# Rebalancing of the query-projection evacuation between the Scalar and Vector engines: a shorter handed-over group list, the latent block's high copy, and the window time budget

A Trainium2 kernel in raw Bass, reviewed for correctness before it was run.

## The reference

~~~python
import numpy as np
import jax
import jax.numpy as jnp
def _softmax(x, axis=-1):
    return jax.nn.softmax(x, axis=axis)
def _gelu(x):
    return jax.nn.gelu(x, approximate=True)
def _silu(x):
    return jax.nn.silu(x)
def _sigmoid(x):
    return jax.nn.sigmoid(x)
def _layernorm(x, axis=-1, eps=1e-05):
    m = jnp.mean(x, axis=axis, keepdims=True)
    v = jnp.var(x, axis=axis, keepdims=True)
    return (x - m) / jnp.sqrt(v + eps)
def _scatter_add(tgt, idx, src, axis=0):
    return tgt.at[idx].add(src)
def _segment_sum(src, seg, n):
    return jax.ops.segment_sum(src, seg, n)
kernel_name = 'mk_adaln_d1_jaxref_r8_47fcbb'
def setup_inputs(seed: int=0):
    np.random.seed(seed)
    _w = jnp.asarray
    def _L0_attn_setup():
        import math
        import jax, jax.numpy as jnp
        import numpy as np
        H = 32
        NOPE = 64
        ROPE = 64
        VD = 128
        QHD = NOPE + ROPE
        KVR = 32
        EPS = 1e-06
        def _yarn_cos_sin(seq_len, dim=ROPE, base=10000.0, factor=128.0, beta_fast=32.0, beta_slow=1.0, orig_max=1024, mscale=1.0, mscale_all_dim=1.0):
            def corr_dim(r):
                return dim * math.log(orig_max / (r * 2 * math.pi)) / (2 * math.log(base))
            low = max(math.floor(corr_dim(beta_fast)), 0)
            high = min(math.ceil(corr_dim(beta_slow)), dim - 1)
            hi = high + 0.001 if low == high else float(high)
            ramp = np.clip((np.arange(dim // 2, dtype=np.float32) - low) / (hi - low), 0.0, 1.0)
            inv_freq_mask = 1.0 - ramp
            freq_extra = 1.0 / base ** (np.arange(0, dim, 2, dtype=np.float32) / dim)
            freq_inter = freq_extra / factor
            inv_freq = freq_inter * (1.0 - inv_freq_mask) + freq_extra * inv_freq_mask
            t = np.arange(seq_len, dtype=np.float32)
            freqs = np.outer(t, inv_freq)
            emb = np.concatenate([freqs, freqs], axis=-1)
            def gm(s, m):
                return 1.0 if s <= 1 else 0.1 * m * math.log(s) + 1.0
            ms = gm(factor, mscale) / gm(factor, mscale_all_dim)
            return (jnp.asarray(np.cos(emb) * ms), jnp.asarray(np.sin(emb) * ms))
        def _rmsnorm(x, w, eps=EPS):
            var = jnp.mean(jnp.square(x), axis=-1, keepdims=True)
            return x * jax.lax.rsqrt(var + eps) * w
        def _deinterleave(x):
            d = x.shape[-1]
            x = x.reshape(*x.shape[:-1], d // 2, 2)
            return jnp.concatenate([x[..., 0], x[..., 1]], axis=-1)
        def _rotate_half(x):
            d = x.shape[-1] // 2
            return jnp.concatenate([-x[..., d:], x[..., :d]], axis=-1)
        def _apply_rope(x, cos, sin):
            return x * cos + _rotate_half(x) * sin
        key = jax.random.key(seed)
        ks = jax.random.split(key, 6)
        B, S, D = (1, 256, 512)
        std = 0.02
        return {'x': jax.random.normal(ks[0], (B, S, D), dtype=jnp.float32), 'wq_a': jax.random.normal(ks[1], (128, D), dtype=jnp.float32) * std, 'q_a_ln_w': jnp.ones((128,), dtype=jnp.float32), 'wq_b': jax.random.normal(ks[2], (H * QHD, 128), dtype=jnp.float32) * std, 'wkv_a': jax.random.normal(ks[3], (KVR + ROPE, D), dtype=jnp.float32) * std, 'kv_a_ln_w': jnp.ones((KVR,), dtype=jnp.float32), 'wkv_b': jax.random.normal(ks[4], (H * (NOPE + VD), KVR), dtype=jnp.float32) * std, 'wo': jax.random.normal(ks[5], (D, H * VD), dtype=jnp.float32) * std}
    _L0_attn_in = _L0_attn_setup()
    def _L0_ffn_setup():
        import jax, jax.numpy as jnp
        import numpy as np
        B, S, D, I = (4, 256, 512, 1376)
        def _dequant_matmul(x, w_int8, scale):
            w = w_int8.astype(x.dtype)
            return jnp.einsum('bsd,od->bso', x, w) * scale
        key = jax.random.key(seed)
        ks = jax.random.split(key, 7)
        x = jax.random.normal(ks[0], (B, S, D), dtype=jnp.float32)
        gate_w = jax.random.randint(ks[1], (I, D), -127, 128, dtype=jnp.int32)
        up_w = jax.random.randint(ks[2], (I, D), -127, 128, dtype=jnp.int32)
        down_w = jax.random.randint(ks[3], (D, I), -127, 128, dtype=jnp.int32)
        gate_s = jax.random.uniform(ks[4], (1,), dtype=jnp.float32) * 0.01 + 0.001
        up_s = jax.random.uniform(ks[5], (1,), dtype=jnp.float32) * 0.01 + 0.001
        down_s = jax.random.uniform(ks[6], (1,), dtype=jnp.float32) * 0.01 + 0.001
        return {'x': x, 'gate_w': gate_w, 'gate_s': gate_s, 'up_w': up_w, 'up_s': up_s, 'down_w': down_w, 'down_s': down_s}
    _L0_ffn_in = _L0_ffn_setup()
    _L0_c = _w((lambda *s: np.random.randn(*s).astype(np.float32) * 0.05)(1, 512))
    _L0_wmod = _w((lambda *s: np.random.randn(*s).astype(np.float32) * 0.05)(512, 6 * 512) * 512 ** (-0.5))
    _d = {'L0_attn_x': _L0_attn_in['x'], 'L0_attn_wq_a': _L0_attn_in['wq_a'], 'L0_attn_q_a_ln_w': _L0_attn_in['q_a_ln_w'], 'L0_attn_wq_b': _L0_attn_in['wq_b'], 'L0_attn_wkv_a': _L0_attn_in['wkv_a'], 'L0_attn_kv_a_ln_w': _L0_attn_in['kv_a_ln_w'], 'L0_attn_wkv_b': _L0_attn_in['wkv_b'], 'L0_attn_wo': _L0_attn_in['wo'], 'L0_ffn_gate_w': _L0_ffn_in['gate_w'], 'L0_ffn_gate_s': _L0_ffn_in['gate_s'], 'L0_ffn_up_w': _L0_ffn_in['up_w'], 'L0_ffn_up_s': _L0_ffn_in['up_s'], 'L0_ffn_down_w': _L0_ffn_in['down_w'], 'L0_ffn_down_s': _L0_ffn_in['down_s'], 'L0_c': _L0_c, 'L0_wmod': _L0_wmod}
    _x0 = _d['L0_attn_x']
    _d['L0_attn_x'] = jax.random.normal(jax.random.fold_in(jax.random.key(seed), 1), (1, 1024, 512), dtype=_x0.dtype)
    del _x0
    return _d
def reference(L0_attn_x, L0_attn_wq_a, L0_attn_q_a_ln_w, L0_attn_wq_b, L0_attn_wkv_a, L0_attn_kv_a_ln_w, L0_attn_wkv_b, L0_attn_wo, L0_ffn_gate_w, L0_ffn_gate_s, L0_ffn_up_w, L0_ffn_up_s, L0_ffn_down_w, L0_ffn_down_s, L0_c, L0_wmod):
    def _L0_attn_ref(x, wq_a, q_a_ln_w, wq_b, wkv_a, kv_a_ln_w, wkv_b, wo):
        import math
        import jax, jax.numpy as jnp
        import numpy as np
        H = 32
        NOPE = 64
        ROPE = 64
        VD = 128
        QHD = NOPE + ROPE
        KVR = 32
        EPS = 1e-06
        def _yarn_cos_sin(seq_len, dim=ROPE, base=10000.0, factor=128.0, beta_fast=32.0, beta_slow=1.0, orig_max=1024, mscale=1.0, mscale_all_dim=1.0):
            def corr_dim(r):
                return dim * math.log(orig_max / (r * 2 * math.pi)) / (2 * math.log(base))
            low = max(math.floor(corr_dim(beta_fast)), 0)
            high = min(math.ceil(corr_dim(beta_slow)), dim - 1)
            hi = high + 0.001 if low == high else float(high)
            ramp = np.clip((np.arange(dim // 2, dtype=np.float32) - low) / (hi - low), 0.0, 1.0)
            inv_freq_mask = 1.0 - ramp
            freq_extra = 1.0 / base ** (np.arange(0, dim, 2, dtype=np.float32) / dim)
            freq_inter = freq_extra / factor
            inv_freq = freq_inter * (1.0 - inv_freq_mask) + freq_extra * inv_freq_mask
            t = np.arange(seq_len, dtype=np.float32)
            freqs = np.outer(t, inv_freq)
            emb = np.concatenate([freqs, freqs], axis=-1)
            def gm(s, m):
                return 1.0 if s <= 1 else 0.1 * m * math.log(s) + 1.0
            ms = gm(factor, mscale) / gm(factor, mscale_all_dim)
            return (jnp.asarray(np.cos(emb) * ms), jnp.asarray(np.sin(emb) * ms))
        def _rmsnorm(x, w, eps=EPS):
            var = jnp.mean(jnp.square(x), axis=-1, keepdims=True)
            return x * jax.lax.rsqrt(var + eps) * w
        def _deinterleave(x):
            d = x.shape[-1]
            x = x.reshape(*x.shape[:-1], d // 2, 2)
            return jnp.concatenate([x[..., 0], x[..., 1]], axis=-1)
        def _rotate_half(x):
            d = x.shape[-1] // 2
            return jnp.concatenate([-x[..., d:], x[..., :d]], axis=-1)
        def _apply_rope(x, cos, sin):
            return x * cos + _rotate_half(x) * sin
        B, S, D = x.shape
        m = 0.1 * 1.0 * math.log(128.0) + 1.0
        softmax_scale = QHD ** (-0.5) * m * m
        q = _rmsnorm(x @ wq_a.T, q_a_ln_w) @ wq_b.T
        q = q.reshape(B, S, H, QHD)
        q_nope, q_pe = (q[..., :NOPE], q[..., NOPE:])
        ckv_kpe = x @ wkv_a.T
        ckv, k_pe = (ckv_kpe[..., :KVR], ckv_kpe[..., KVR:])
        kv = _rmsnorm(ckv, kv_a_ln_w) @ wkv_b.T
        kv = kv.reshape(B, S, H, NOPE + VD)
        k_nope, v = (kv[..., :NOPE], kv[..., NOPE:])
        cos, sin = _yarn_cos_sin(S)
        q_pe = _apply_rope(_deinterleave(q_pe), cos[None, :, None, :], sin[None, :, None, :])
        k_pe = _apply_rope(_deinterleave(k_pe), cos[None, :, :], sin[None, :, :])
        q_full = jnp.concatenate([q_nope, q_pe], axis=-1)
        k_full = jnp.concatenate([k_nope, jnp.broadcast_to(k_pe[:, :, None, :], (B, S, H, ROPE))], axis=-1)
        scores = jnp.einsum('bqhd,bkhd->bhqk', q_full, k_full) * softmax_scale
        causal = jnp.tril(jnp.ones((S, S), dtype=bool))
        scores = jnp.where(causal[None, None], scores, jnp.finfo(scores.dtype).min)
        attn = jax.nn.softmax(scores, axis=-1)
        out = jnp.einsum('bhqk,bkhd->bqhd', attn, v).reshape(B, S, H * VD)
        return out @ wo.T
    def _L0_ffn_ref(x, gate_w, gate_s, up_w, up_s, down_w, down_s):
        import jax, jax.numpy as jnp
        import numpy as np
        B, S, D, I = (4, 256, 512, 1376)
        def _dequant_matmul(x, w_int8, scale):
            w = w_int8.astype(x.dtype)
            return jnp.einsum('bsd,od->bso', x, w) * scale
        gate = jax.nn.silu(_dequant_matmul(x, gate_w, gate_s))
        up = _dequant_matmul(x, up_w, up_s)
        out = _dequant_matmul(gate * up, down_w, down_s)
        return out.astype(x.dtype)
    x = L0_attn_x
    mod = (_silu(L0_c) @ L0_wmod).reshape(L0_c.shape[0], 6, 1, -1)
    sa, ca, ga, sb, cb, gb = (mod[:, 0], mod[:, 1], mod[:, 2], mod[:, 3], mod[:, 4], mod[:, 5])
    ga = (2 * (ga >= 0) - 1) * jnp.maximum(jnp.abs(ga), 0.25)
    gb = (2 * (gb >= 0) - 1) * jnp.maximum(jnp.abs(gb), 0.25)
    h = _layernorm(x, axis=-1) * (1 + ca) + sa
    x = x + ga * _L0_attn_ref(h, L0_attn_wq_a, L0_attn_q_a_ln_w, L0_attn_wq_b, L0_attn_wkv_a, L0_attn_kv_a_ln_w, L0_attn_wkv_b, L0_attn_wo)
    h = _layernorm(x, axis=-1) * (1 + cb) + sb
    x = x + gb * _L0_ffn_ref(h, L0_ffn_gate_w, L0_ffn_gate_s, L0_ffn_up_w, L0_ffn_up_s, L0_ffn_down_w, L0_ffn_down_s)
    return x
_drawn_inputs = setup_inputs
def setup_inputs(seed=0):
    import zlib
    import numpy as np
    out = dict(_drawn_inputs(seed))
    spreads = {'L0_attn_q_a_ln_w': (1.0, 0.6), 'L0_attn_kv_a_ln_w': (1.0, 0.6)}
    factors = {'L0_attn_wq_a': 8.0,
     'L0_attn_wq_b': 8.0,
     'L0_attn_wkv_a': 8.0,
     'L0_attn_wkv_b': 8.0,
     'L0_attn_wo': 8.0}
    for name, (base, spread) in spreads.items():
        noise = np.random.default_rng([zlib.crc32(name.encode()), seed]).standard_normal(out[name].shape)
        drawn = base * np.exp(spread * noise) if base else spread * noise
        out[name] = jnp.asarray(drawn.astype(out[name].dtype))
    for name, factor in factors.items():
        out[name] = (out[name] * factor).astype(out[name].dtype)
    return out
~~~

## The kernel before

This version passed the check below.

Parts that the change does not touch are left out, as marked.

~~~python
import concourse.bass as bass
from concourse import mybir
from concourse.alu_op_type import AluOpType as ALU
from contextlib import ExitStack
import math
import numpy as np
F32 = mybir.dt.float32
F32R = mybir.dt.float32r
BF16 = mybir.dt.bfloat16
I32 = mybir.dt.int32
ACT = mybir.ActivationFunctionType
AX = mybir.AxisListType
P = 128
S, D, H = 1024, 512, 32
R, L, HALF = 128, 32, 32
NOPE, VD = 64, 128
I = 1376
G, HG = 8, 4
KR = 2 * HALF + L
KD = D // P
NS = S // P
QB = 512
NQB = S // QB
NC, IT = I // P, I % P
NCH = NC + 1
EPS_RMS, EPS_LN = 1e-6, 1e-5
FLOOR = 0.25
MASKED = -1e30
STEPS = [(qb, kt) for qb in range(NQB) for kt in range((qb + 1) * QB // P)]
NSTEP = len(STEPS)
ADDS = [s for s in range(NSTEP) if STEPS[s][1] > 0]
NADD = len(ADDS)
ROWS = R + KR + 2 * HALF
KV = R + 2 * HALF
MOD_ORDER = [1, 0, 4, 3, 2, 5]
def maxima_parts():
    parts = []
    for qt in range(NS):
        for lo in range(0, (qt + 1) * P, 512):
            w = min(512, (qt + 1) * P - lo)
            n = 512 // w
            parts += [(qt, lo, w, h, n) for h in range(0, HG, n)]
    return sorted(parts, key=lambda part: (part[0] >= NS // 2, part[3] + part[4]))
PARTS = maxima_parts()
HANDED = (1, 2)
def softmax_scale():
    m = 0.1 * math.log(128.0) + 1.0
    return (NOPE + 2 * HALF) ** -0.5 * m * m
def width(s):
    qb, kt = STEPS[s]
    return min(QB, (qb + 1) * QB - kt * P)
def units_of(s):
    return width(s) // P
def first_tile(s):
    return (STEPS[s][0] + 1) * QB // P - units_of(s)
EXPS = [(s, i, min(2, units_of(s) - i)) for s in range(NSTEP) for i in range(0, units_of(s), 2)]
NEXP = len(EXPS)
FIRST_EXP = [min(e for e in range(NEXP) if EXPS[e][0] == s) for s in range(NSTEP)]
LAST_EXP = [max(e for e in range(NEXP) if EXPS[e][0] == s) for s in range(NSTEP)]
DIAGONALS = [s for s in range(NSTEP) if first_tile(s) == STEPS[s][1]]
UNITS = [(s, i) for s in range(NSTEP) for i in range(units_of(s))]
NUNIT = len(UNITS)
VALUE_LAG, ADD_LAG = 3, 2
def due(n, lag):
    return [((n - lag) // NUNIT * -1, s) for s in range(NSTEP) if UNITS.index((s, units_of(s) - 1)) == (n - lag) % NUNIT]
VALUES = [due(n, VALUE_LAG) for n in range(NUNIT)]
SUMS = [due(n, ADD_LAG) for n in range(NUNIT)]
LATE_VALUES = [s for n in range(NUNIT) for ago, s in VALUES[n] if ago]
LATE_SUMS = [s for n in range(NUNIT) for ago, s in SUMS[n] if ago]
def blocks_of(qb):
    return (qb + 1) * QB // P
class Signals:
    def __init__(self, sem):
        self.c, self.small, self.rope, self.tables, self.wa = (
            sem("c_loaded"), sem("small_loaded"), sem("rope_loaded"), sem("tables_loaded"), sem("wa_loaded"))
        self.x = [sem(f"x_tile{st}") for st in range(NS)]
        self.wm = [sem(f"wmod{n}_loaded") for n in range(6)]
        self.w, self.xr, self.wv = sem("weights_loaded"), sem("x_reloaded"), sem("wv_loaded")
        self.wo = [sem("wo_even_loaded"), sem("wo_odd_loaded")]
        self.const, self.one, self.silu, self.scb = sem("constants"), sem("bias_row"), sem("silu_c"), sem("scb")
        self.lnq, self.bias = sem("lnq_scaled"), sem("projection_bias")
        self.m, self.mc = sem("mod_products"), sem("mod_copied")
        self.mv, self.sq, self.rs, self.xn = sem("moments"), sem("roots"), sem("rstd"), sem("x_normal")
        self.wah, self.wal = sem("wa_high"), sem("wa_low")
        self.tr, self.hi, self.lo = sem("h_turned"), sem("h_high"), sem("h_low")
        self.pj, self.ss, self.rt, self.inv = sem("projected"), sem("squares"), sem("rms_roots"), sem("rms_inverse")
        self.cr, self.kr, self.t2 = sem("latents_read"), sem("key_made"), sem("latents_turned")
        self.qh, self.ql = sem("latents_high"), sem("latents_low")
        self.wf, self.wh, self.wl = sem("w_folded"), sem("w_high"), sem("w_low")
        self.side, self.free = sem("side_filled"), [sem(f"side_bank{b}_free") for b in range(3)]
        self.rp = sem("rotary_products")
        self.re, self.th, self.lh, self.tl = sem("rotated"), sem("rot_high"), sem("latent_high"), sem("rot_low")
        self.q = [[sem(f"q_half{hf}_sent{h}") for h in range(HG)] for hf in range(2)]
        self.nm, self.nd = sem("maxima_joined"), sem("maxima_sent")
        self.mask = sem("masks")
        self.sc, self.p, self.pv = sem("scores"), sem("weights"), sem("values")
# ... lines 97 to 109 left out
class Memory:
    def __init__(self, nc):
# ... lines 112 to 133 left out
        self.Q = take("Q", [P, 2, 2, NQB, HG, QB], F32R)
        self.TQ = take("TQ", [P, 3, 2, S], F32R)
        wide = self.at
        self.wide = take("wide", [P, NC, S])
# ... lines 138 to 187 left out
        self.at = big
        self.AH = take("AH", [P, 2, G, P], F32R)
        self.AL = take("AL", [P, 2, G, P], F32R)
        self.Y = take("Y", [P, 2, D])
        self.xn2 = take("xn2", [P, 2, D])
        self.full2 = take("full2", [P, 2, KD, P])
        self.at = big
        self.DH = take("DH", [P, NCH, D], F32R)
        self.DL = take("DL", [P, NCH, D], F32R)
        self.at = rest
        self.Y2 = take("Y2", [P, 2, D])
        self.OT = take("OT", [P, 2, D])
        assert self.at <= late
        self.x1 = self.TQ[:, 0:2].bitcast(F32).rearrange("p b l (n d) -> p (b l n) d", d=D)
        self.wo_slot = self.TQ[:, 2].bitcast(F32)
        self.MH = self.Q[:, 0, 0].rearrange("p f h q -> p (f h) q")
        self.ML = self.Q[:, 0, 1].rearrange("p f h q -> p (f h) q")
        self.h2H, self.h2L = [self.Q[:, 1, hl].rearrange("p f h q -> p (f h q)").rearrange("p (k s) -> p k s", s=S)
                              for hl in range(2)]
        self.attn = self.wide[:, 0:G, :]
        self.SUM = [self.wide[:, G:G + 2, :].rearrange("p c (h q) -> p (c h) q", q=QB), self.PR[:, 2]]
        self.scb = self.wide[:, 1, 0:D].rearrange("p (k n) -> p k n", k=KD)
        late_mod = [self.wide[:, 2 + 2 * n:4 + 2 * n, :].rearrange("p c (k d) -> p (c k) d", d=D) for n in range(3)]
        self.wmod = [self.PR[:, 0], self.PR[:, 1], late_mod[2], late_mod[0], late_mod[0], late_mod[1]]
        self.WO = [self.RT[:], self.wo_slot.rearrange("p l (n d) -> p (l n) d", d=D)]
        self.WV = self.RE[:].rearrange("p a (g h l) -> p (a g) h l", h=HG, l=L)
        self.FH, self.FL = [self.Q[:, 0, hl].rearrange("p f h q -> p (f h q)")
                            .rearrange("p (b w k m) -> p b w k m", b=2, w=2, k=KD) for hl in range(2)]
        self.SG = self.wo_slot[:, 0, :]
        self.hid_rest = self.wo_slot[:, 1, :]
        self.HH, self.HL = [[self.hidden_part(hl, b) for b in range(2)] for hl in range(2)]
    def take(self, name, shape, dt=F32):
        size = 2 if dt == BF16 else 4
        for n in shape[1:]:
            size *= n
        offset = self.at
        self.at += (size + 31) // 32 * 32
        assert self.at <= 229344, name
        return self.nc.alloc_sbuf_tensor_at(name, shape, dt, offset=offset)
    def hidden_part(self, hl, b):
        whole = self.Q[:, b, hl].rearrange("p f h q -> p (f h q)")
        lo = whole.shape[1] // 2 if b == 0 else 0
        return whole[:, lo:lo + NCH * P].rearrange("p (c n) -> p c n", n=P)
    def key_parts(self, b):
        return self.key[:, b].rearrange("p (n c) -> p c n", c=3)
    def slot(self, s):
        qb, kt = STEPS[s]
        return self.SUM[qb] if kt == 0 else self.PR[:, ADDS.index(s) % 2]
    def out_of(self, g, qb):
        return self.attn[:, g, qb * QB:(qb + 1) * QB]
QUERY_PLACES = [(0.10, ("w", 0), 0.5), (0.105, ("w", 1), 0.15), (0.11, ("w", 2), 0.15), (0.26, ("even", 0), 1.2),
                (0.29, ("odd", 0), 1.2), (0.34, ("lat", 0), 0.7), (0.38, ("split", 0), 0.0),
                (0.47, ("even", 1), 1.2), (0.50, ("odd", 1), 1.2), (0.55, ("lat", 1), 0.7), (0.60, ("split", 1), 0.0)]
WINDOW_US = 57.0
SLACK = 0.04
def maxima_places(begin, end):
    cost = [0.14 + w * n / 960 for _, _, w, _, n in PARTS]
    places = [(begin + (end - begin) * sum(cost[:k]) / sum(cost), ("part", k), cost[k]) for k in range(len(PARTS))]
    return places + [(end + 0.02, ("join",), 0.1), (end + 0.07, ("rows",), 0.3)]
def group_places(g, places):
    return [(place, (name[0], g) + name[1:], 0.0 if name[0] in ("even", "odd") and g in HANDED else busy)
            for place, name, busy in places]
def window_table(w):
    places = []
    if w == G - 1:
        places += group_places(w, [(0.06 + 0.1 * m, ("fold", m), 1.3) for m in range(G)])
        places += group_places(w, [(0.3 + 0.3 * n, ("gate", n), 2.5) for n in range(2)])
    else:
        places += group_places(w + 1, maxima_places(0.04, 0.78))
        if w < G - 2:
            places += group_places(w + 2, QUERY_PLACES)
    if w == 0:
        places += [(0.55, ("modrow", 0, 0), 0.7), (0.65, ("modrow", 0, 1), 0.7), (0.72, ("mod", 0, 2), 0.2)]
    if w == 1:
        places.append((0.1, ("mod", w, 3), 0.2))
    if w > 0:
        places += [(0.15, ("den", w - 1, 1), 0.7), (0.16, ("inv", w - 1, 1), 0.8), (0.24, ("norm", w - 1, 1), 0.0)]
    places += [(0.42, ("den", w, 0), 0.7), (0.43, ("inv", w, 0), 0.8), (0.50, ("norm", w, 0), 0.0)]
    places.sort(key=lambda x: x[0])
    table = []
    free = 0.0
    for n in range(NUNIT):
        place = (n + 1) / NUNIT
        for ago, s in SUMS[n]:
            if s in ADDS:
                free = max(free, place) + (HG * width(s) / 960 + 0.07) / WINDOW_US
        names = []
        while places and (n == NUNIT - 1 or max(places[0][0], free - SLACK) <= place):
            _, name, busy = places.pop(0)
            names.append(name)
            free = max(free, place) + busy / WINDOW_US
        table.append(names)
    return table
TABLES = [window_table(w) for w in range(G)]
FIRST_FOLDS = [("w", 0, i) for i in range(3)]
FIRST_QUERIES = [[(kind, 0, hf) for kind in ("even", "odd", "lat", "split")] for hf in range(2)]
FIRST_MAXIMA = [key for _, key, _ in sorted(group_places(0, maxima_places(0.04, 0.84)) + group_places(1, QUERY_PLACES),
                                            key=lambda x: x[0])]
BANKED = ("w", "even", "odd", "lat", "part", "rows", "den", "fold", "mod", "modrow")
def side_turns():
    order = FIRST_FOLDS + FIRST_QUERIES[0] + FIRST_QUERIES[1] + FIRST_MAXIMA
    for w in range(G):
        for names in TABLES[w]:
            order += names
    order.append(("den", G - 1, 1))
    return {key: n for n, key in enumerate(key for key in order if key[0] in BANKED)}
TURN = side_turns()
DEN0 = {w: TURN[("den", w, 0)] for w in range(G)}
DEN1 = {w: TURN[("den", w, 1)] for w in range(G)}
def bank_of(turn):
    return 5 + turn % 3
def freed(key):
    return TURN[key] // 3 + 1
def sp_program(nc, t, out, M, S_):
# ... lines 302 to 312 left out
    def send_queries(g, hf):
# ... lines 314 to 317 left out
        for h in range(HG):
            sp.dma_start(M.Q[0:KR, g % 2, :, hf, h, :].bitcast(F32),
                         M.TQ[h * L:(h + 1) * L, :, :, cols].bitcast(F32)).then_inc(S_.q[hf][h], 16)
    def send_maxima(g):
        wait_free(sp, ("rows", g))
# ... lines 323 to 389 left out
def pe_program(nc, M, PS, S_):
# ... lines 391 to 418 left out
    def project_inputs(st):
# ... lines 420 to 425 left out
        for n, (h, w) in enumerate(((M.hH[:, st], M.WAH), (M.hL[st], M.WAH), (M.hH[:, st], M.WAL))):
            if n == 2:
                pe.wait_ge(S_.wal, 1)
            for k in range(KD):
                pe.matmul(PS[:, 2 + b, 0:ROWS], h[:, k, :], w[:, k, :], start=(n == 0 and k == 0), stop=False)
        pe.wait_ge(S_.one, 2)
        pe.wait_ge(S_.bias, 2)
# ... lines 433 to 443 left out
    def side_bank(turn):
        if turn >= 3:
            pe.wait_ge(S_.free[turn % 3], turn // 3)
        return PS[:, bank_of(turn), :]
    def fold_nope(g, i):
        bank = side_bank(TURN[("w", g, i)])
# ... lines 450 to 453 left out
    def project_queries(kind, g, hf):
        block = ("even", "odd", "lat").index(kind)
        cols = slice(hf * 512, hf * 512 + 512)
        bank = side_bank(TURN[(kind, g, hf)])
# ... lines 458 to 463 left out
    def maxima_part(g, k):
# ... lines 465 to 468 left out
        for i in range(n):
            pe.wait_ge(S_.q[qt // 4][h0 + i], 16 * (g + 1))
            ins = pe.matmul(bank[:, i * w:(i + 1) * w], M.Q[0:KR, g % 2, 0, qt // 4, h0 + i, qs],
                            M.KH[0:KR, lo:lo + w], start=(i == 0), stop=(i == n - 1 and not diagonal))
        if diagonal:
            corner = bank[:, 0:n * w].rearrange("p (h k) -> p h k", k=w)[:, :, w - P:]
# ... lines 475 to 493 left out
    def side(key):
        kind, g = key[0:2]
        if kind == "w":
            fold_nope(g, key[2])
        elif kind in ("even", "odd", "lat"):
            project_queries(kind, g, key[2])
        elif kind == "part":
            maxima_part(g, key[2])
        elif kind == "rows":
            maxima_rows(g)
        elif kind == "den":
            denominator(g, key[2])
        elif kind == "mod":
            mod_columns(key[2], side_bank(TURN[key])[:, 0:KD]).then_inc(S_.side, 1)
        elif kind == "modrow":
            mod_rows(key[2], side_bank(TURN[key])).then_inc(S_.side, 1)
        elif kind == "fold":
            fold_values(key[2])
    def scores(w, s, i):
        qb, kt = STEPS[s]
        e = FIRST_EXP[s] + i // 2
        turn = NEXP * w + e
        if i % 2 == 0 and turn >= 2:
            pe.wait_ge(S_.p, turn - 1)
        if s == 0 and i == 0:
            pe.wait_ge(S_.nd, 16 * (w + 1))
        ks = slice(kt * P, (kt + 1) * P)
        q0 = (first_tile(s) + i) * P - qb * QB
        qs = slice(q0, q0 + P)
        dst = PS[:, 2 * (turn % 2) + i % 2, :]
        diagonal = i == 0 and s in DIAGONALS
        pe.matmul(dst, M.KH[0:KR + 1, ks], M.Q[0:KR + 1, w % 2, 0, qb, :, qs], start=True, stop=False)
        pe.matmul(dst, M.KL[0:KR, ks], M.Q[0:KR, w % 2, 0, qb, :, qs], start=False, stop=False)
        ins = pe.matmul(dst, M.KH[0:KR, ks], M.Q[0:KR, w % 2, 1, qb, :, qs], start=False, stop=not diagonal)
        if diagonal:
            ins = pe.matmul(dst, M.maskb[:], M.identb[:].unsqueeze(1).broadcast_to([P, HG, P]), start=False, stop=True)
        if i + 1 == EXPS[e][1] + EXPS[e][2]:
            ins.then_inc(S_.sc, 1)
    def values(w, s):
        qb, kt = STEPS[s]
        wd = width(s)
        pe.wait_ge(S_.p, NEXP * w + LAST_EXP[s] + 1)
        if kt == 0 and 2 * w + qb > 0:
            pe.wait_ge(S_.o, 2 * w + qb)
        for h in range(HG):
# ... lines 539 to 579 left out
    def products(st):
# ... lines 581 to 584 left out
        for n, (a, w) in enumerate(((M.AH, M.MH), (M.AL, M.MH), (M.AH, M.ML))):
            for g in range(G):
                ins = pe.matmul(PS[:, b, :], a[:, b, g, :], w[:, g, :], start=(n == 0 and g == 0), stop=(n == 2 and g == G - 1))
        ins.then_inc(S_.y, 1)
    def turn_hidden(st):
# ... lines 590 to 602 left out
    def gate_up(ch):
# ... lines 604 to 607 left out
        for w, hf in ((0, 0), (1, 0), (0, 1), (1, 1)) if ch == 0 else ((0, 0), (0, 1), (1, 0), (1, 1)):
            if ch == 0 and w == 0:
                pe.wait_ge(S_.lo2, NS // 2 * (hf + 1))
            for n, (a, h) in enumerate(((M.FH, M.h2H), (M.FL, M.h2H), (M.FH, M.h2L))):
                for k in range(KD):
                    ins = pe.matmul(PS[0:m, 4 * b + 2 * w + hf, :], a[:, b, w, k, 0:m],
                                    h[:, k, hf * 512:(hf + 1) * 512],
                                    start=(n == 0 and k == 0), stop=(n == 2 and k == KD - 1))
            if hf == 1:
                ins.then_inc((S_.fg, S_.fu)[w], 1)
            if ch == 0 and (w, hf) == (0, 0):
                turn_hidden(NS - 1)
    def down(st):
# ... lines 621 to 623 left out
        for rest, chunks in ((0, range(NC)), (1, (NC,))):
            pe.wait_ge(S_.hl, 2 * st + 1 + rest)
            k = IT if rest else P
            for n, (a, w) in enumerate(((M.HH, M.DH), (M.HL, M.DH), (M.HH, M.DL))):
                for ch in chunks:
                    ins = pe.matmul(PS[:, b, :], a[b][0:k, ch, :], w[0:k, ch, :],
                                    start=(n == 0 and ch == 0), stop=(n == 2 and rest == 1))
        ins.then_inc(S_.y2, 1)
    for ch in range(NCH):
# ... lines 633 to 637 left out
def act_program(nc, t, M, PS, S_):
    act = nc.scalar
    act.wait_ge(S_.const, 5)
    act.wait_ge(S_.c, 16)
    act.activation(M.silu_c[:], M.cT[:], ACT.Silu).then_inc(S_.silu, 1)
    def root(st):
        act.wait_ge(S_.mv, 2 * st + 2)
        act.activation(M.rstd[:, st:st + 1], M.mv[:, st, 1:2], ACT.Sqrt, bias=M.eps[:, 1:2]).then_inc(S_.sq, 1)
    def weights_modulated():
        act.wait_ge(S_.wa, 16)
        act.wait_ge(S_.mc, 2)
        for k in range(KD):
            ins = act.activation(M.WAH[:, k, :], M.WA[:, k, :], ACT.Copy, scale=M.mod_col[:, 0, k:k + 1])
        ins.then_inc(S_.wah, 1)
    def normalise_input(st):
        act.wait_ge(S_.rs, 2 * st + 2)
        act.activation(M.x[:, st, :], M.x[:, st, :], ACT.Identity, scale=M.rstd[:, st:st + 1],
                       bias=M.shift[:, st:st + 1]).then_inc(S_.xn, 1)
    def h_high(st):
        act.wait_ge(S_.tr, st + 1)
        act.activation(M.hH[:, st].rearrange("p k n -> p (k n)"), PS[:, st % 2, :], ACT.Copy).then_inc(S_.hi, 1)
    def roots(st):
        b = st % 2
        bank = PS[:, 2 + b, :]
        act.wait_ge(S_.pj, st + 1)
        if st >= 2:
            act.wait_ge(S_.cr, st - 1)
        act.activation(M.squares[:, b, 0:R], bank[:, 0:R], ACT.Square, scale=R ** -0.5,
                       accum_out=M.ms[:, b, 0:1]).then_inc(S_.ss, 1)
        act.activation(M.squares[:, b, R:], bank[:, KV:KV + L], ACT.Square, scale=L ** -0.5,
                       accum_out=M.ms[:, b, 1:2]).then_inc(S_.ss, 1)
        act.wait_ge(S_.ss, 2 * st + 2)
        act.activation(M.rms[:, b, :], M.ms[:, b, :], ACT.Sqrt, bias=M.eps[:, 0:1]).then_inc(S_.rt, 1)
    def latents_high(st):
        b = st % 2
        cols = slice(st * P, (st + 1) * P)
        half = PS[:, 4, :]
        act.wait_ge(S_.t2, st + 1)
        act.activation(M.QNH[:, cols], half[:, 0:P], ACT.Copy)
        act.activation(M.KH[0:KR, cols], half[0:KR, P:2 * P], ACT.Copy).then_inc(S_.qh, 1)
    def weights_high(g):
        act.wait_ge(S_.wf, g + 1)
        for i in range(3):
            act.wait_ge(S_.free[TURN[("w", g, i)] % 3], freed(("w", g, i)))
        act.activation(M.WH[:], M.WF[:], ACT.Copy).then_inc(S_.wh, 1)
    def queries_copied(kind, g, hf):
        turn = TURN[(kind, g, hf)]
        act.wait_ge(S_.side, turn + 1)
        act.wait_ge(S_.re, 2 * (2 * g + hf))
        act.activation(M.RT[:, ("even", "odd").index(kind), :], PS[:, bank_of(turn), :], ACT.Copy).then_inc(
            S_.free[turn % 3], 1)
    def latent_high(g, hf):
        turn = TURN[("lat", g, hf)]
        cols = slice(hf * 512, hf * 512 + 512)
        if g > 0:
            for h in range(HG):
                act.wait_ge(S_.q[hf][h], 16 * g)
        act.wait_ge(S_.side, turn + 1)
        act.activation(M.TQ[:, 2, 0, cols], PS[:, bank_of(turn), :], ACT.Copy).then_inc(S_.lh, 1)
    def split_high(g, hf):
        cols = slice(hf * 512, hf * 512 + 512)
        if g > 0:
            for h in range(HG):
                act.wait_ge(S_.q[hf][h], 16 * g)
        act.wait_ge(S_.re, 2 * (2 * g + hf) + 2)
        act.activation(M.TQ[:, 0:2, 0, cols], M.RE[:], ACT.Copy).then_inc(S_.th, 1)
    def side(key):
        if key[0] == "w" and key[2] == 2:
            weights_high(key[1])
        elif key[0] in ("even", "odd") and key[1] in HANDED:
            queries_copied(key[0], key[1], key[2])
        elif key[0] == "lat":
            latent_high(key[1], key[2])
        elif key[0] == "split":
            split_high(key[1], key[2])
    def exponentials(w, e):
        s, i, n = EXPS[e]
        qb, kt = STEPS[s]
        turn = NEXP * w + e
        act.wait_ge(S_.sc, turn + 1)
        if i == 0 and kt == 0:
            if w > 0:
                act.wait_ge(S_.side, (DEN0, DEN1)[qb][w - 1] + 1)
        elif i == 0:
            j = ADDS.index(s)
            before = NSTEP * w + ADDS[j - 2] - (NSTEP if j < 2 else 0)
            if before > 0:
                act.wait_ge(S_.pv, before + 1)
                act.wait_ge(S_.ad, NADD * w + j - 1)
        banks = PS[:, 2 * (turn % 2):2 * (turn % 2) + n, :].rearrange("p u (h q) -> p u h q", q=P)
        tiles = M.slot(s)[:, :, i * P:(i + n) * P].rearrange("p h (u q) -> p u h q", q=P)
        act.activation(tiles, banks, ACT.Exp).then_inc(S_.p, 1)
    def empty(w, qb):
        act.wait_ge(S_.pv, NSTEP * w + (4 if qb == 0 else NSTEP))
        act.activation(M.out_of(w, qb), PS[:, 4, :], ACT.Copy).then_inc(S_.o, 1)
    root(0)
    for st in range(NS + 1):
        if st + 1 < NS:
            root(st + 1)
        if st < NS:
            normalise_input(st)
        if st > 0:
            h_high(st - 1)
    weights_modulated()
    for st in range(NS + 2):
        if st < NS:
            roots(st)
        if 0 <= st - 2 < NS:
            latents_high(st - 2)
        if st == 1:
            for key in FIRST_FOLDS:
                side(key)
        if st == NS - 2:
            for key in FIRST_QUERIES[0][:3]:
                side(key)
        if st == NS - 1:
            side(FIRST_QUERIES[0][3])
    for key in FIRST_QUERIES[1] + FIRST_MAXIMA:
        side(key)
    for w in range(G):
        for n, (s, i) in enumerate(UNITS):
            e = FIRST_EXP[s] + i // 2
            if i + 1 == EXPS[e][1] + EXPS[e][2]:
                exponentials(w, e)
            for ago, before in VALUES[n]:
                if ago <= w and before in (3, NSTEP - 1):
                    empty(w - ago, STEPS[before][0])
            for name in TABLES[w][n]:
# ... lines 766 to 811 left out
    def hidden_high(st, rest):
        b = st % 2
        if not rest:
            if st >= 2:
                act.wait_ge(S_.y2, st - 1)
# ... lines 817 to 842 left out
def dve_program(nc, M, PS, S_):
# ... lines 844 to 881 left out
        dve.tensor_tensor(M.rot[:, b, 0, :], bank[:, R:KV], M.rope_k[:, st, 0, :], ALU.mult)
        dve.tensor_tensor(M.rot[:, b, 1, :], bank[:, KV + L:ROWS], M.rope_k[:, st, 1, :], ALU.mult)
        dve.wait_ge(S_.inv, st + 1)
        dve.tensor_scalar(M.qn[:, b, :], bank[:, 0:R], M.rms[:, b, 0:1], None, ALU.mult)
        dve.scalar_tensor_tensor(out=M.key_parts(b)[:, 2], in0=bank[:, KV:KV + L], scalar=M.rms[:, b, 1:2],
                                 in1=M.lnkv[:], op0=ALU.mult, op1=ALU.mult).then_inc(S_.cr, 1)
    def latents_low(st):
        b = st % 2
        cols = slice(st * P, (st + 1) * P)
        half = PS[:, 4, :]
        dve.wait_ge(S_.qh, st + 1)
        dve.tensor_tensor(M.QNL[:, cols], half[:, 0:P], M.QNH[:, cols].bitcast(F32), ALU.subtract)
        dve.tensor_tensor(M.KL[0:KR, cols], half[0:KR, P:2 * P], M.KH[0:KR, cols].bitcast(F32),
                          ALU.subtract).then_inc(S_.ql, 1)
    def weights_folded(g, i):
        turn = TURN[("w", g, i)]
        h0, h1 = ((0, 2), (2, 3), (3, 4))[i]
        if i == 0:
            dve.wait_ge(S_.w, 48 * (g + 1))
            if g == 0:
                dve.wait_ge(S_.lnq, 1)
            if g > 0:
                dve.wait_ge(S_.wl, g)
            dve.tensor_scalar(M.WF[:, 0:2 * P], M.WP[:], M.lnq[:], None, ALU.mult).then_inc(S_.wf, 1)
        dve.wait_ge(S_.side, turn + 1)
        dve.tensor_scalar(M.WF[:, 2 * P + h0 * L:2 * P + h1 * L], PS[:, bank_of(turn), h0 * L:h1 * L], M.lnq[:], None,
                          ALU.mult).then_inc(S_.free[turn % 3], 1)
    def even(g, hf):
        turn = TURN[("even", g, hf)]
        cols = slice(hf * 512, hf * 512 + 512)
        half = 2 * g + hf
        dve.wait_ge(S_.side, turn + 1)
        if half > 0:
            dve.wait_ge(S_.re, 2 * half)
        dve.tensor_tensor(M.RT[:, 0, :], PS[:, bank_of(turn), :], M.cos[:, cols], ALU.mult)
        dve.tensor_tensor(M.RT[:, 3, :], PS[:, bank_of(turn), :], M.sin[:, cols], ALU.mult).then_inc(S_.free[turn % 3], 1)
    def odd(g, hf):
        turn = TURN[("odd", g, hf)]
        cols = slice(hf * 512, hf * 512 + 512)
        dve.wait_ge(S_.side, turn + 1)
        dve.tensor_tensor(M.RT[:, 1, :], PS[:, bank_of(turn), :], M.sin[:, cols], ALU.mult)
        dve.tensor_tensor(M.RT[:, 2, :], PS[:, bank_of(turn), :], M.cos[:, cols], ALU.mult).then_inc(S_.free[turn % 3], 1)
        if (g, hf) == (0, 1):
            for kind in ("even", "odd"):
                dve.wait_ge(S_.free[TURN[(kind, g, hf)] % 3], freed((kind, g, hf)))
            dve.wait_ge(S_.tl, 1)
            dve.tensor_tensor(M.RE[:, 0, :], M.RT[:, 0, :], M.RT[:, 1, :], ALU.subtract).then_inc(S_.re, 1)
            dve.tensor_tensor(M.RE[:, 1, :], M.RT[:, 2, :], M.RT[:, 3, :], ALU.add).then_inc(S_.re, 1)
    def latent(g, hf):
        turn = TURN[("lat", g, hf)]
        cols = slice(hf * 512, hf * 512 + 512)
        dve.wait_ge(S_.lh, 2 * g + hf + 1)
        dve.tensor_tensor(M.TQ[:, 2, 1, cols], PS[:, bank_of(turn), :], M.TQ[:, 2, 0, cols].bitcast(F32),
                          ALU.subtract).then_inc(S_.free[turn % 3], 1)
    def split_low_first(hf):
        cols = slice(hf * 512, hf * 512 + 512)
        dve.wait_ge(S_.free[TURN[("lat", 0, hf)] % 3], freed(("lat", 0, hf)))
        dve.wait_ge(S_.th, hf + 1)
        dve.tensor_tensor(M.TQ[:, 0:2, 1, cols], M.RE[:], M.TQ[:, 0:2, 0, cols].bitcast(F32),
                          ALU.subtract).then_inc(S_.tl, 1)
    def part_reduced(g, k):
        qt, lo, w, h0, n = PARTS[k]
        turn = TURN[("part", g, k)]
        dst = M.NMb[:, h0:h0 + n, qt % 4] if lo > 0 else M.NMa[:, qt // 4, h0:h0 + n, qt % 4]
        dve.wait_ge(S_.side, turn + 1)
        dve.tensor_reduce(dst, PS[:, bank_of(turn), 0:n * w].rearrange("p (h k) -> p h k", k=w), axis=AX.X, op=ALU.max,
                          negate=True).then_inc(S_.free[turn % 3], 1)
    def join(g):
        for k in (len(PARTS) - 3, len(PARTS) - 2, len(PARTS) - 1):
            dve.wait_ge(S_.free[TURN[("part", g, k)] % 3], freed(("part", g, k)))
        dve.tensor_tensor(M.NMa[:, 1], M.NMa[:, 1], M.NMb[:], ALU.min).then_inc(S_.nm, 1)
    def rows_copied(g):
        turn = TURN[("rows", g)]
        dve.wait_ge(S_.side, turn + 1)
        if g > 0:
            dve.wait_ge(S_.nd, 16 * g)
        dve.tensor_copy(M.NM[:], PS[0:HG * NS, bank_of(turn), 0:P]).then_inc(S_.free[turn % 3], 1)
    def mod_copied(key):
        turn = TURN[key]
        dve.wait_ge(S_.side, turn + 1)
        dve.tensor_scalar(M.mod_col[:, key[2], :], PS[:, bank_of(turn), 0:KD], 1.0 if key[2] % 2 == 0 else 0.0, None,
                          ALU.add).then_inc(S_.free[turn % 3], 1)
    def gate_copied(key):
        turn = TURN[key]
        dve.wait_ge(S_.side, turn + 1)
        dve.tensor_copy((M.gate_a, M.gate_b)[key[2]][:], PS[:, bank_of(turn), :]).then_inc(S_.free[turn % 3], 1)
    def sums_copied(w, qb):
        turn = (DEN0, DEN1)[qb][w]
        dve.wait_ge(S_.side, turn + 1)
        if 2 * w + qb > 0:
            dve.wait_ge(S_.no, 2 * w + qb)
        dve.transpose(M.RD[:], PS[:, bank_of(turn), :]).then_inc(S_.free[turn % 3], 1)
    def invert(w, qb):
        half = 2 * w + qb
        dve.wait_ge(S_.free[(DEN0, DEN1)[qb][w] % 3], freed(("den", w, qb)))
        dve.reciprocal(M.inverse[:], M.RD[:].rearrange("p (n l) -> p n l", l=L)[:, :, 0]).then_inc(S_.rd, 1)
        dve.wait_ge(S_.rd, 2 * half + 1)
        dve.transpose(M.RD[:].rearrange("p (n l) -> p n l", l=L),
                      M.inverse[:].unsqueeze(2).broadcast_to([P, QB // L, L])).then_inc(S_.rd, 1)
    def fold_copied(m):
        turn = TURN[("fold", G - 1, m)]
        dve.wait_ge(S_.side, turn + 1)
        if m == 0:
            dve.wait_ge(S_.sc, NEXP * (G - 1))
        dve.tensor_copy(M.MH[:, m, :], PS[:, bank_of(turn), :]).then_inc(S_.mh, 1)
        dve.wait_ge(S_.mh, m + 1)
        dve.tensor_tensor(M.ML[:, m, :], PS[:, bank_of(turn), :], M.MH[:, m, :].bitcast(F32),
                          ALU.subtract).then_inc(S_.free[turn % 3], 1)
    def floor_gate(n):
# ... lines 991 to 999 left out
    def side(key):
        kind, g = key[0:2]
        if kind == "w":
            weights_folded(g, key[2])
        elif kind == "even" and g not in HANDED:
            even(g, key[2])
        elif kind == "odd" and g not in HANDED:
            odd(g, key[2])
        elif kind == "lat":
            latent(g, key[2])
        elif kind == "split" and (g, key[2]) == (0, 1):
            split_low_first(key[2])
        elif kind == "part":
            part_reduced(g, key[2])
        elif kind == "join":
            join(g)
        elif kind == "rows":
            rows_copied(g)
        elif kind == "mod":
            mod_copied(key)
        elif kind == "modrow":
            gate_copied(key)
        elif kind == "den":
            sums_copied(g, key[2])
        elif kind == "inv":
            invert(g, key[2])
        elif kind == "fold":
            fold_copied(key[2])
        elif kind == "gate":
            floor_gate(key[2])
    def add(w, s):
# ... lines 1031 to 1077 left out
    for w in range(G):
        for n in range(NUNIT):
            for ago, s in SUMS[n]:
                if ago <= w and s in ADDS:
                    add(w - ago, s)
            for name in TABLES[w][n]:
# ... lines 1084 to 1141 left out
    def hidden_low(st, rest):
        b = st % 2
        dve.wait_ge(S_.hh, 2 * st + 1 + rest)
        if not rest:
            dve.tensor_tensor(M.HL[b][:, 0:NC, :], M.wide[:, :, st * P:(st + 1) * P], M.HH[b][:, 0:NC, :].bitcast(F32),
                              ALU.subtract).then_inc(S_.hl, 1)
# ... lines 1148 to 1176 left out
def pool_program(nc, M, S_):
# ... lines 1178 to 1207 left out
    def rotate(g, hf):
        half = 2 * g + hf
        for kind in ("even", "odd"):
            pool.wait_ge(S_.free[TURN[(kind, g, hf)] % 3], freed((kind, g, hf)))
        pool.wait_ge(S_.tl, half)
        pool.tensor_tensor(M.RE[:, 0, :], M.RT[:, 0, :], M.RT[:, 1, :], ALU.subtract).then_inc(S_.re, 1)
        pool.tensor_tensor(M.RE[:, 1, :], M.RT[:, 2, :], M.RT[:, 3, :], ALU.add).then_inc(S_.re, 1)
    def rotate_even(g, hf):
        cols = slice(hf * 512, hf * 512 + 512)
        half = 2 * (g - 1) + hf
        pool.wait_ge(S_.free[TURN[("even", g, hf)] % 3], freed(("even", g, hf)))
        pool.tensor_tensor(M.RT[:, 3, :], M.RT[:, 0, :], M.sin[:, cols], ALU.mult).then_inc(S_.rp, 1)
        pool.wait_ge(S_.rp, 4 * half + 1)
        pool.tensor_tensor(M.RT[:, 0, :], M.RT[:, 0, :], M.cos[:, cols], ALU.mult).then_inc(S_.rp, 1)
    def rotate_odd(g, hf):
        cols = slice(hf * 512, hf * 512 + 512)
        half = 2 * (g - 1) + hf
        pool.wait_ge(S_.free[TURN[("odd", g, hf)] % 3], freed(("odd", g, hf)))
        pool.tensor_tensor(M.RT[:, 2, :], M.RT[:, 1, :], M.cos[:, cols], ALU.mult).then_inc(S_.rp, 1)
        pool.wait_ge(S_.rp, 4 * half + 3)
# ... lines 1228 to 1232 left out
    def split_low(g, hf):
        cols = slice(hf * 512, hf * 512 + 512)
        pool.wait_ge(S_.free[TURN[("lat", g, hf)] % 3], freed(("lat", g, hf)))
        pool.wait_ge(S_.th, 2 * g + hf + 1)
        pool.tensor_tensor(M.TQ[:, 0:2, 1, cols], M.RE[:], M.TQ[:, 0:2, 0, cols].bitcast(F32),
                           ALU.subtract).then_inc(S_.tl, 1)
    def normalise(w, qb):
# ... lines 1240 to 1242 left out
    def side(key):
        kind, g = key[0:2]
        if kind == "w" and key[2] == 2:
            weights_low(g)
        elif kind == "even" and g in HANDED:
            rotate_even(g, key[2])
        elif kind == "odd" and g in HANDED:
            rotate_odd(g, key[2])
        elif kind == "odd" and (g, key[2]) != (0, 1):
            rotate(g, key[2])
        elif kind == "split" and (g, key[2]) != (0, 1):
            split_low(g, key[2])
        elif kind == "norm":
            normalise(g, key[2])
    for st in range(NS):
# ... lines 1258 to 1293 left out
def build(nc, t, out):
    with ExitStack() as top:
        S_ = Signals(lambda name: top.enter_context(nc.semaphore(name)))
        PS = top.enter_context(nc.psum_tensor("PS", [P, 8, 512], F32))
        M = Memory(nc)
# ... lines 1299 to 1316 left out
def kernel(**inputs):
# ... lines 1318 to 1327 left out
    t = {
# ... lines 1329 to 1333 left out
        "lnkv": np.tile(a["L0_attn_kv_a_ln_w"], (P, 1)),
        "ffn_s": np.tile(np.concatenate([a["L0_ffn_gate_s"], a["L0_ffn_up_s"], a["L0_ffn_down_s"]]), (P, 1)),
        "cos": np.tile(cosT, (4, 1)),
        "sin": np.tile(sinT, (4, 1)),
# ... lines 1338 to 1350 left out
    for name, v in t.items():
        v = np.ascontiguousarray(v)
        arrays["in_" + name] = v
        aps[name] = nc.dram_tensor("in_" + name, v.shape, mybir.dt.from_np(v.dtype), kind="ExternalInput").ap()
    out = nc.dram_tensor("out_0", (S, D), F32, kind="ExternalOutput").ap()
# ... lines 1356 to 1359 left out
~~~

## The change

The change moves work off the Scalar engine, which paces the attention windows with its exponentials. Group 2's rotary blocks go back to the Vector engine. The high half of the latent query block is now rounded into `TQ` by a Vector `tensor_copy` for every group except group 1, just before the Vector engine subtracts it from the same bank to form the low half. The time budget of `lat` in `QUERY_PLACES` grows from 0.7 to 1.3 to cover two Vector passes.

~~~diff
--- before.py
+++ after.py
@@ -41,9 +41,9 @@
             n = 512 // w
             parts += [(qt, lo, w, h, n) for h in range(0, HG, n)]
     return sorted(parts, key=lambda part: (part[0] >= NS // 2, part[3] + part[4]))
 PARTS = maxima_parts()
-HANDED = (1, 2)
+HANDED = (1,)
 def softmax_scale():
     m = 0.1 * math.log(128.0) + 1.0
     return (NOPE + 2 * HALF) ** -0.5 * m * m
 def width(s):
@@ -235,10 +235,10 @@
         return self.SUM[qb] if kt == 0 else self.PR[:, ADDS.index(s) % 2]
     def out_of(self, g, qb):
         return self.attn[:, g, qb * QB:(qb + 1) * QB]
 QUERY_PLACES = [(0.10, ("w", 0), 0.5), (0.105, ("w", 1), 0.15), (0.11, ("w", 2), 0.15), (0.26, ("even", 0), 1.2),
-                (0.29, ("odd", 0), 1.2), (0.34, ("lat", 0), 0.7), (0.38, ("split", 0), 0.0),
-                (0.47, ("even", 1), 1.2), (0.50, ("odd", 1), 1.2), (0.55, ("lat", 1), 0.7), (0.60, ("split", 1), 0.0)]
+                (0.29, ("odd", 0), 1.2), (0.34, ("lat", 0), 1.3), (0.38, ("split", 0), 0.0),
+                (0.47, ("even", 1), 1.2), (0.50, ("odd", 1), 1.2), (0.55, ("lat", 1), 1.3), (0.60, ("split", 1), 0.0)]
 WINDOW_US = 57.0
 SLACK = 0.04
 def maxima_places(begin, end):
     cost = [0.14 + w * n / 960 for _, _, w, _, n in PARTS]
@@ -688,11 +688,10 @@
             S_.free[turn % 3], 1)
     def latent_high(g, hf):
         turn = TURN[("lat", g, hf)]
         cols = slice(hf * 512, hf * 512 + 512)
-        if g > 0:
-            for h in range(HG):
-                act.wait_ge(S_.q[hf][h], 16 * g)
+        for h in range(HG):
+            act.wait_ge(S_.q[hf][h], 16 * g)
         act.wait_ge(S_.side, turn + 1)
         act.activation(M.TQ[:, 2, 0, cols], PS[:, bank_of(turn), :], ACT.Copy).then_inc(S_.lh, 1)
     def split_high(g, hf):
         cols = slice(hf * 512, hf * 512 + 512)
@@ -705,9 +704,9 @@
         if key[0] == "w" and key[2] == 2:
             weights_high(key[1])
         elif key[0] in ("even", "odd") and key[1] in HANDED:
             queries_copied(key[0], key[1], key[2])
-        elif key[0] == "lat":
+        elif key[0] == "lat" and key[1] in HANDED:
             latent_high(key[1], key[2])
         elif key[0] == "split":
             split_high(key[1], key[2])
     def exponentials(w, e):
@@ -929,8 +928,13 @@
             dve.tensor_tensor(M.RE[:, 1, :], M.RT[:, 2, :], M.RT[:, 3, :], ALU.add).then_inc(S_.re, 1)
     def latent(g, hf):
         turn = TURN[("lat", g, hf)]
         cols = slice(hf * 512, hf * 512 + 512)
+        if g not in HANDED:
+            if g > 0:
+                for h in range(HG):
+                    dve.wait_ge(S_.q[hf][h], 16 * g)
+            dve.tensor_copy(M.TQ[:, 2, 0, cols], PS[:, bank_of(turn), :]).then_inc(S_.lh, 1)
         dve.wait_ge(S_.lh, 2 * g + hf + 1)
         dve.tensor_tensor(M.TQ[:, 2, 1, cols], PS[:, bank_of(turn), :], M.TQ[:, 2, 0, cols].bitcast(F32),
                           ALU.subtract).then_inc(S_.free[turn % 3], 1)
     def split_low_first(hf):
~~~

## The check

The check is the build for the chip, then a run in the instruction-level simulator with its race detector on. The run must end, and the outputs must be finite and agree with the reference within bounds. The ways it can end:

A. it passes
B. a data race: two accesses to the same memory (SBUF, PSUM or DRAM) that nothing orders, a PSUM bank conflict among them
C. a semaphore race: a wait that different increments can meet, or an increment or clear that is not ordered with a wait and can change what the wait sees
D. deadlock or hang: instructions wait on each other for ever, whether the build finds the cycle, the simulator stops, or the run times out
E. NaN or inf turns up in an output or on the way
F. wrong values: finite, but they differ from the reference by more than the check allows
G. a read of memory that was never written or still holds another tile's data, or an access out of bounds
H. the build refuses the kernel: no space, an operand or instruction that the hardware rules do not allow, or a check of the builder such as low-precision accumulation
I. the chip stops the program with an error

## The review, before the run

**Side bank of `lat`, PE write then Vector read (highest risk).**
- PE fills `PS[:, bank_of(turn), :]` in `project_queries`, and the consumers' signal for a filled bank is `S_.side` reaching `turn + 1`. Every other first reader of a side bank shown waits for it, among them `even`, `odd`, `weights_folded`, `part_reduced`, `rows_copied`, `sums_copied`, `fold_copied`.
- `latent` never carried that wait. It was covered through ACT: `latent_high` does `act.wait_ge(S_.side, turn + 1)` and then increments `S_.lh`, and `latent` waits on `S_.lh`.
- In the new branch, `if g not in HANDED`, the Vector engine issues `dve.tensor_copy(M.TQ[:, 2, 0, cols], PS[:, bank_of(turn), :])` itself. Only the `S_.q` waits precede it, and for `g == 0` nothing does. The later `dve.wait_ge(S_.lh, 2 * g + hf + 1)` is met by this same copy, so it says nothing about PE.

**Can another wait cover it?**
- Group 0, half 0: the fold turns are 0, 1, 2, then even is 3, odd 4, lat 5, in bank 7. The last side wait inside the query sequence is `odd`'s `S_.side >= 5`. The lat matmuls are announced by `S_.side` 6, which is not awaited.
- Half 1: even, odd, lat are turns 6, 7, 8. `odd(0, 1)` adds waits on its own `free` increments and on `S_.tl >= 1`. That chain reaches back to half 0 and not to turn 8, whose announcement is 9.
- Groups 2 to 7: `S_.q[hf][h] >= 16 * g` proves that group g-1's queries were sent. This protects `TQ` and says nothing about PE's new bank contents.
- In the windows, `add` follows older weights (`ADD_LAG` is 2), and earlier side keys have smaller turns. Neither covers the current lat turn.
- Vector work on `odd` may often give PE time to finish, but no semaphore orders the two accesses. An early arrival would also put a PE write and a Vector read on one bank and quadrant, which the Trainium skill's PSUM page describes as a collision.

**`S_.lh` counts.** Group 0 adds 1 and 2 from the Vector engine, group 1 adds 3 and 4 from ACT, and groups 2 to 7 add 5 to 16 from the Vector engine. ACT's group 1 copy waits for a side turn that PE reaches only after later reuse of group 0's lat banks, which needs their `free` increments. The two producers are therefore ordered.

**`TQ` reuse.** The four `q` waits moved with the copy, and they precede both the copy and the subtract. The subtract follows its own copy through `S_.lh`, as a same-engine read after write needs. This is safe.

**`free` counts.** There is still one increment per lat turn, on the subtract. The total is right. The increment inherits the missing order with PE.

**Group 2's rotary path.** `HANDED` is tested on ACT, Vector and Pool alike. Group 2 now uses `even`, `odd` and `rotate`, with `even` waiting `S_.re >= 2 * half`. Pool's `rp` numbering, `2 * (g - 1) + hf`, is right with only group 1 handed. This is safe.

**The unconditional wait in `latent_high`.** It is reached only for `g == 1`, so it waits for 16. This is safe.

**Window tables.** All engines derive them from the same `QUERY_PLACES`, so a longer `lat` changes placement consistently. No new waiting cycle is visible: the sends of group g-1's queries wait only for work placed ahead of the window that holds group g's `lat`.

**Dtypes and numerics.** A Vector `tensor_copy` from fp32 PSUM into an F32R tile is already used for `M.MH`. The high-and-low split stays consistent because the subtract reads back the stored high part.

The place that deserves the least trust is the new `dve.tensor_copy` in `latent`, which reads a bank with no wait on PE.

A 4%, B 88%, C 2%, D 1%, E 1%, F 1%, G 2%, H 1%, I 0%.

Forecast: B.

## The result

The version failed with a data race.

~~~text
PsumBankConflict: PSUM bank conflict (core 0): DVE READ(PS) and the earlier PE WRITE(PS) both use PSUM bank 7, partitions 0-31, and nothing orders them: the earlier instruction is PE instruction #189 and engine DVE is only synchronized with PE instructions through #186. Two engines may not access one 2048-byte PSUM bank within the same 32-partition quadrant at the same time, reads included and whether or not their bytes overlap (here partitions 0-127 on PE and 0-127 on DVE): the bank is one single-ported RAM per partition and the hardware does not arbitrate. On trn2 the NEFF runs to completion and NRT reports TRAINIUM_NC_ERROR_TYPE_PSUM_COLLISION (NRT_EXEC_COMPLETED_WITH_ERR, code 1004), a colliding read can return corrupted data and a colliding Activation or DVE write is mostly dropped; measured for every pairing of a PE write, an Activation read or write and a DVE read or write in one block, clean across quadrants and across banks. Order the two with a semaphore wait, or put them on different banks. (neuron-cc's scheduler fences such pairs, in a pass concourse does not run; Tile serializes the accesses to each PSUM bank.)
Prior Instruction I-3743 :  PE Matmult out=[dt.float32@PS_set+3584:[[4096, 128], [1, 512]]] in=[dt.float32r@QNL_72_set:[[1024, 128], [1, 512]], dt.float32r@WH_84_set+256:[[384, 128], [1, 128]]] start_tensor_calc=False stop_tensor_calc=True tile_size=(128, 128) tile_position=(0, 0)  update:S[side_filled]++1
Current Instruction I-1850 : DVE TensorCopy out=[dt.float32r@TQ_66_set+4096:[[6144, 128], [1, 512]]] in=[dt.float32@PS_set+3584:[[4096, 128], [1, 512]]]  update:S[latent_high]++1
~~~

## The repair

A later version passed the same check. Against the failing version:

~~~diff
--- before.py
+++ after.py
@@ -927,18 +927,19 @@
             dve.tensor_tensor(M.RE[:, 0, :], M.RT[:, 0, :], M.RT[:, 1, :], ALU.subtract).then_inc(S_.re, 1)
             dve.tensor_tensor(M.RE[:, 1, :], M.RT[:, 2, :], M.RT[:, 3, :], ALU.add).then_inc(S_.re, 1)
     def latent(g, hf):
         turn = TURN[("lat", g, hf)]
         cols = slice(hf * 512, hf * 512 + 512)
         if g not in HANDED:
             if g > 0:
                 for h in range(HG):
                     dve.wait_ge(S_.q[hf][h], 16 * g)
+            dve.wait_ge(S_.side, turn + 1)
             dve.tensor_copy(M.TQ[:, 2, 0, cols], PS[:, bank_of(turn), :]).then_inc(S_.lh, 1)
         dve.wait_ge(S_.lh, 2 * g + hf + 1)
         dve.tensor_tensor(M.TQ[:, 2, 1, cols], PS[:, bank_of(turn), :], M.TQ[:, 2, 0, cols].bitcast(F32),
                           ALU.subtract).then_inc(S_.free[turn % 3], 1)
     def split_low_first(hf):
         cols = slice(hf * 512, hf * 512 + 512)
         dve.wait_ge(S_.free[TURN[("lat", 0, hf)] % 3], freed(("lat", 0, hf)))
         dve.wait_ge(S_.th, hf + 1)
         dve.tensor_tensor(M.TQ[:, 0:2, 1, cols], M.RE[:], M.TQ[:, 0:2, 0, cols].bitcast(F32),
~~~

## Why

The fault is in the new branch of `latent`. It issues `dve.tensor_copy(M.TQ[:, 2, 0, cols], PS[:, bank_of(turn), :])`, the first read of a side bank that PE fills, with no wait for that fill before it.

Before the change the Scalar engine made this copy. `latent_high` does `act.wait_ge(S_.side, turn + 1)`, reads the bank and increments `S_.lh`. The Vector engine's `dve.wait_ge(S_.lh, 2 * g + hf + 1)` therefore carried the order with PE at second hand, through ACT.

The change moves the copy to the Vector engine and narrows the ACT side to `key[0] == "lat" and key[1] in HANDED`. The Vector engine now increments `S_.lh` itself for every group but 1. The remaining `S_.lh` wait comes after the copy and is met by it, so it says nothing about PE.

The message fits group 0, half 0:
- `TURN` gives the three folds 0 to 2, then even 3, odd 4 and lat 5. `bank_of(5)` is 5 + 5 % 3 = 7, the reported bank, and PS offset 3584 is 7 × 512.
- The destination offset 4096 in `TQ` (`[P, 3, 2, S]`) is block 2, high half, column 0: half 0's latent block.
- The matmul reads `QNL` from column 0 and `WH` from column 256, and it carries `S[side_filled]++1`. That increment is the one the copy did not await.
- The last Vector wait on PE in `side` order is in `odd(0, 0)`, for `S_.side` 5. Instructions #186 and #189 differ by three. That fits three matmuls per block, with #186 ending odd and #189 ending lat. The body of `project_queries` is left out, so this count is an inference.

For `g == 0` the failing `latent` makes no wait at all before the copy. For later groups the `S_.q` waits show that group g-1's queries were sent, which protects `TQ` and not the bank.

The repair adds one line before the copy: `dve.wait_ge(S_.side, turn + 1)`. The matmul named in the message is the one that updates `side_filled`, so the wait makes the whole fill precede the copy. The subtract follows on the same engine after `S_.lh`. The next fill is still held off by the subtract's `free` increment. This cures the fault and does not only silence the check, because a real semaphore order replaces the lost one. The line serves both halves of every group that is not handed over.

The other edits stand unchanged in the version that passed: `HANDED = (1,)`, the 1.3 budget for `lat`, the unconditional `S_.q` waits in `latent_high` and the ACT filter. The filter is the other half of the move that dropped the order, and it is sound once the wait is there. The budget and the `S_.q` edit have nothing to do with the fault. The group reported was outside the old handed list too, so shortening that list did not cause this report.

The run stopped at the first conflict. That group 0's other half and groups 2 to 7 would have raised it is read from the code, not run. Whether the two accesses truly overlapped in time is not settled: the tool reports only that nothing orders them.

## On a chip

Yes, if the copy reaches the bank while PE is still writing it: the Trainium skill's PSUM page says such a pair on one bank and quadrant raises a collision error with status 1004 and that the read mostly returns wrong data. A copy that ran before the fill would take whatever the bank held before, by the code. No hardware run is shown, so how often the timing would allow either is open.

## The review in hindsight

The review was right in cause and letter. The deciding step was asking what had ordered `latent` with PE before: it noted that the function "never carried that wait" and "was covered through ACT". It then saw that the remaining `S_.lh` wait "is met by this same copy".

It closed the substitutes one by one. Its counts, turn 5 in bank 7 with the last awaited `S_.side` at 5 against the needed 6, match the reported bank and fit the three-instruction gap in the message. It also saw that the `S_.q` waits protect `TQ` and say nothing about the bank.

One remark had no support in the lines shown: that Vector work on `odd` "may often give PE time to finish". No timing of the two streams was worked out, but nothing in the forecast rested on it.

## What to carry to other kernels

When a step moves from one engine to another, list every wait the old engine made before it, and carry each one that the new engine does not already make ahead of the moved step. A consumer may have been ordered with a producer only through the engine that is being removed. A wait whose last increment now comes from the waiting engine itself may no longer carry the order that came through the old engine. For PSUM, check that the first reader of a bank on each engine waits, directly or through another engine, for the last matmul that fills it.
